# A change to a kernel

A Trainium2 kernel in raw Bass. Each change is traced through the code before it is run; then its result is given, and at the end why.

## The inputs

From the reference program:

~~~python
kernel_name = 'mk_seq_postln_d1_jaxref_r4_c9e7ab'
_drawn_inputs = setup_inputs
def setup_inputs(seed: int=0):
    np.random.seed(seed)
    _w = jnp.asarray
    def _L0_attn_setup():
        import jax, jax.numpy as jnp
        import numpy as np
        B, T, D_MODEL, D_STATE = (8, 512, 256, 64)
        key = jax.random.key(seed)
        ks = jax.random.split(key, 11)
        def lecun(k, shape):
            fan_in = shape[0]
            return jax.random.normal(k, shape, jnp.float32) / jnp.sqrt(jnp.float32(fan_in))
        return {'x': jax.random.normal(ks[0], (B, T, D_MODEL), jnp.float32), 'W_in': lecun(ks[1], (D_MODEL, D_STATE)), 'b_in': jnp.zeros((D_STATE,), jnp.float32), 'W_gate': lecun(ks[2], (D_MODEL, D_MODEL)), 'b_gate': jnp.zeros((D_MODEL,), jnp.float32), 'A': lecun(ks[3], (D_STATE, D_STATE)), 'Bm': lecun(ks[4], (D_STATE, D_STATE)), 'C': lecun(ks[5], (D_MODEL, D_STATE)), 'D': lecun(ks[6], (D_MODEL, D_STATE)), 'W_out': lecun(ks[7], (D_MODEL, D_MODEL)), 'b_out': jnp.zeros((D_MODEL,), jnp.float32)}
    _L0_attn_in = _L0_attn_setup()
    def _L0_ffn_setup():
        import jax, jax.numpy as jnp
        import numpy as np
        def _binarize(w):
            alpha = jax.lax.stop_gradient(jnp.mean(jnp.abs(w), axis=1, keepdims=True))
            bw = alpha * jnp.sign(w)
            return w + jax.lax.stop_gradient(bw - w)
        key = jax.random.key(seed)
        k1, k2, k3, k4, k5 = jax.random.split(key, 5)
        D, H = (256, 1024)
        x = jax.random.normal(k1, (64, 196, D), dtype=jnp.float32)
        w1 = jax.random.normal(k2, (H, D), dtype=jnp.float32) * 0.02
        b1 = jax.random.normal(k3, (H,), dtype=jnp.float32) * 0.02
        w2 = jax.random.normal(k4, (D, H), dtype=jnp.float32) * 0.02
        b2 = jax.random.normal(k5, (D,), dtype=jnp.float32) * 0.02
        return {'x': x, 'w1': w1, 'b1': b1, 'w2': w2, 'b2': b2}
    _L0_ffn_in = _L0_ffn_setup()
    _d = {'L0_attn_x': _L0_attn_in['x'], 'L0_attn_W_in': _L0_attn_in['W_in'], 'L0_attn_b_in': _L0_attn_in['b_in'], 'L0_attn_W_gate': _L0_attn_in['W_gate'], 'L0_attn_b_gate': _L0_attn_in['b_gate'], 'L0_attn_A': _L0_attn_in['A'], 'L0_attn_Bm': _L0_attn_in['Bm'], 'L0_attn_C': _L0_attn_in['C'], 'L0_attn_D': _L0_attn_in['D'], 'L0_attn_W_out': _L0_attn_in['W_out'], 'L0_attn_b_out': _L0_attn_in['b_out'], 'L0_ffn_w1': _L0_ffn_in['w1'], 'L0_ffn_b1': _L0_ffn_in['b1'], 'L0_ffn_w2': _L0_ffn_in['w2'], 'L0_ffn_b2': _L0_ffn_in['b2']}
    _x0 = _d['L0_attn_x']
    _d['L0_attn_x'] = jax.random.normal(jax.random.fold_in(jax.random.key(seed), 1), (2, 4096, 256), dtype=_x0.dtype)
    del _x0
    return _d
def setup_inputs(seed=0):
    import zlib
    import numpy as np
    out = dict(_drawn_inputs(seed))
    spreads = {'L0_attn_b_in': (0.0, 0.52), 'L0_attn_b_gate': (0.0, 0.727), 'L0_attn_b_out': (0.0, 0.1)}
    factors = {'L0_ffn_b1': 8.0, 'L0_ffn_b2': 2.923}
    for name, (base, spread) in spreads.items():
        noise = np.random.default_rng([zlib.crc32(name.encode()), seed]).standard_normal(out[name].shape)
        drawn = base * np.exp(spread * noise) if base else spread * noise
        out[name] = jnp.asarray(drawn.astype(out[name].dtype))
    for name, factor in factors.items():
        out[name] = (out[name] * factor).astype(out[name].dtype)
    return out
~~~

## The kernel

This version passes the check below. Parts that the changes do not touch are left out, as marked.

~~~python
from contextlib import ExitStack
import concourse.bass as bass
from concourse import mybir
F32 = mybir.dt.float32
F16 = mybir.dt.float16
I32 = mybir.dt.int32
ALU = mybir.AluOpType
ACT = mybir.ActivationFunctionType
AX = mybir.AxisListType
P = 128
STEPS = 4
RING = 3
WARM_UP = 6
WARM = 40
LN_EPS = 1e-5
GUESS_TOLERANCE = 2.0 ** -18
X_SCALE = 1024.0
TOP = 2.0 ** 14
EXPONENT_BITS = 0x7F800000
def gated_rnn_ffn(nc, x, W_in, b_in, W_gate, b_gate, A, Bm, C, D, W_out, b_out, w1, b1, w2, b2, out):
    BATCH, T, DM = x.shape
    NS = A.shape[0]
    H = w1.shape[0]
    KD = DM // P
    HC = H // P
    CHUNKS = P // BATCH
    L = T // CHUNKS
    NB = L // STEPS
    N = STEPS * P
    T0 = L - WARM
    B0 = T0 // STEPS
    LATE = 5
    GATED = NB - LATE
    PREP = 10
# ... lines 35 to 38 left out
    with ExitStack() as ctx:
        def sb(name, shape, dt=F32):
            return ctx.enter_context(nc.sbuf_tensor(name, shape, dt))
        def sem(name):
            return ctx.enter_context(nc.semaphore(name))
        xT = sb("xT", [P, NB, KD, N])
        gT = sb("gT", [P, NB, KD, N])
        hu = sb("hu", [P, L + 1, P])
        w_in = sb("w_in", [P, KD, P])
        w_gate = sb("w_gate", [P, KD, DM])
        w_out = sb("w_out", [P, KD, DM])
        w_rec = sb("w_rec", [P, NS])
        cd_t = sb("cd_t", [P, DM])
        w1s = sb("w1s", [P, KD, H], F16)
# ... lines 53 to 63 left out
        small = sb("small", [P, 32])
        neg_half = sb("neg_half", [P, STEPS])
        flag_i = sb("flag_i", [1, 1], I32)
        ysT = sb("ysT", [P, KD, N])
        x_load = sb("x_load", [P, STEPS, DM])
        x1_rows = sb("x1_rows", [P, STEPS, DM])
        g32 = sb("g32", [P, 2, N])
        hid = sb("hid", [P, 4, 2, N], F16)
        fin = sb("fin", [P, STEPS, DM])
        stats = sb("stats", [P, 2, STEPS, 6])
        moments = sb("moments", [P, 2, STEPS, 2])
        rstd = sb("rstd", [P, 2, STEPS])
        bank = [ctx.enter_context(nc.psum_tensor(f"bank{i}", [P, N], F32)) for i in range(8)]
# ... lines 77 to 80 left out
        s_wc = sem("late_weights_in")
# ... lines 82 to 104 left out
        s_prep = sem("prep_chain")
# ... lines 106 to 119 left out
        s_ymm = sem("y_product")
        s_t = sem("gated_y_ready")
        s_ys = sem("ys_ready")
        s_omm = sem("out_product")
        s_xl = sem("x_reloaded")
        s_xb = sem("x_plus_bias_ready")
        s_ln = sem("norm_chain")
# ... lines 127 to 139 left out
        s_f2 = sem("ffn_product")
# ... lines 141 to 144 left out
        def xrow_buf(slot):
            return gT[:, slot].rearrange("p k n -> p (k n)").rearrange("p (s d) -> p s d", d=DM)
        def rows_of(buf, n):
            return buf[:, n].rearrange("p k n -> p (k n)").rearrange("p (s d) -> p s d", d=DM)
        x1T = xT[:, :, :, :].rearrange("p b k n -> p b (k n)").bitcast(F16).rearrange(
            "p b (h s k r) -> p b h s k r", h=2, s=STEPS, k=KD)
        STAGED = 4
        w1_stage = gT[:, NB - 2:NB].rearrange("p b k n -> p (b k n)").rearrange("p (j d) -> p j d", d=DM)
        w2_stage = gT[:, NB - STAGED:NB - 2].rearrange("p b k n -> p (b k n)").rearrange("p (k h) -> p k h", k=KD)
        w1_sgn = hid[:, 0:2].rearrange("p a b n -> p (a b n)").rearrange("p (j d) -> p j d", d=DM)
        w2_sgn = hid[:, 2:4].rearrange("p a b n -> p (a b n)").rearrange("p (k h) -> p k h", k=KD)
        neg_w1 = ysT[:, :, :].rearrange("p k n -> p (k n)").bitcast(F16).rearrange("p (j d) -> p j d", d=DM)
        neg_w2 = fin[:, :, :].rearrange("p a b -> p (a b)").bitcast(F16).rearrange("p (k h) -> p k h", k=KD)
        cd_stage = x1_rows[:, 0:1, :].rearrange("p a (k n) -> p (a k) n", k=KD)
        diag = x1_rows[:, 1:2, :].rearrange("p a (k n) -> p (a k) n", k=KD)
        end_state = hu[0:NS, L, :].rearrange("p (b c) -> p b c", b=BATCH)[:, :, 0:CHUNKS - 1]
        guess = hu[0:NS, 0, :].rearrange("p (b c) -> p b c", b=BATCH)[:, :, 1:CHUNKS]
        gap = x_load[0:NS, 0, 0:P - BATCH].rearrange("p (b c) -> p b c", b=BATCH)
# ... lines 163 to 169 left out
        hid_scale = small[:, 13:14]
        bound_pow = small[:, 14:15]
        abs_b1 = small[:, 16:16 + HC]
        def apart(eng):
            eng.wait_ge(s_const, 3)
        block = ctx.enter_context(nc.Block())
        @block.sync
        def _(sp):
            for s in range(STEPS):
                sp.dma_start(xrow_buf(0)[:, s, :], x_rows[:, T0 + s, :]).then_inc(s_x0[s], 16)
            for o in range(1, RING):
                sp.dma_start(xrow_buf(o), x_rows[:, T0 + o * STEPS:T0 + (o + 1) * STEPS, :]).then_inc(s_xin[o], 16)
            with sp.Fori(0, (NB - 1 - B0) // RING - 1) as i:
                for q in range(RING):
                    sp.wait_ge(s_xt, i * (RING * STEPS) + (q + 1) * STEPS)
                    sp.dma_start(xrow_buf(q), x_rows[:, bass.ds(i * (RING * STEPS) + (T0 + (RING + q) * STEPS), STEPS), :]
                                 ).then_inc(s_xin[q], 16)
            for o in range(NB - B0 - 1, NB):
                block_o = (B0 + o) % NB
                sp.wait_ge(s_xt, (o - RING + 1) * STEPS)
                sp.dma_start(xrow_buf(o % RING), x_rows[:, block_o * STEPS:(block_o + 1) * STEPS, :]
                             ).then_inc(s_xin[o % RING], 16)
            sp.dma_start(w1_stage, w1.rearrange("(p j) d -> p j d", j=HC)).then_inc(s_w12, 16)
            sp.dma_start(w2_stage, w2.rearrange("(k p) h -> p k h", p=P)).then_inc(s_w12, 16)
            sp.wait_ge(s_done, 1)
            sp.dma_start(x_load[:, :, :], x_rows[:, 0:STEPS, :]).then_inc(s_xl, 16)
            for n in range(1, 4):
                sp.wait_ge(s_xb, n)
                sp.dma_start(x_load[:, :, :], x_rows[:, n * STEPS:(n + 1) * STEPS, :]).then_inc(s_xl, 16)
            with sp.Fori(0, NB - 4) as i:
                sp.wait_ge(s_or, i + 1)
                sp.dma_start(out_rows[:, bass.ds(i * STEPS, STEPS), :], rows_of(gT, i)).then_inc(s_st, 16)
                sp.wait_ge(s_xb, i + 4)
                sp.dma_start(x_load[:, :, :], x_rows[:, bass.ds((i + 4) * STEPS, STEPS), :]).then_inc(s_xl, 16)
            for n in range(NB - 4, NB - 1):
                sp.wait_ge(s_or, n + 1)
                sp.dma_start(out_rows[:, n * STEPS:(n + 1) * STEPS, :], rows_of(gT, n)).then_inc(s_st, 16)
            for pair in range(2):
                sp.wait_ge(s_or, NB + pair)
                at = L - STEPS + 2 * pair
                sp.dma_start(out_rows[:, at:at + 2, :], rows_of(gT, NB - 1)[:, 2 * pair:2 * pair + 2, :]).then_inc(s_st, 16)
            sp.wait_ge(s_st, 16 * (NB + 1))
        @block.gpsimd
        def _(pool):
# ... lines 214 to 223 left out
            pool.tensor_copy(ident16[:, :], ident[:, :]).then_inc(s_const, 1)
            pool.dma_start(cd_stage[:, :, 0:NS], C.rearrange("(k p) s -> p k s", p=P)).then_inc(s_wc, 16)
            pool.dma_start(cd_stage[:, :, NS:2 * NS], D.rearrange("(k p) s -> p k s", p=P)).then_inc(s_wc, 16)
            pool.dma_start(w_out[:, :, :], W_out.rearrange("(k p) m -> p k m", p=P)).then_inc(s_wc, 16)
            pool.dma_start(b1_col[:, :], b1.rearrange("(p j) -> p j", j=HC)).then_inc(s_wc, 16)
            pool.dma_start(half_b_out[:, :], b_out.partition_broadcast(P)).then_inc(s_wc, 16)
            pool.dma_start(b2_row[:, :], b2.partition_broadcast(P)).then_inc(s_wc, 16)
            def align(n, first=False):
                for s in range(STEPS):
                    if not (first and s == 0):
                        apart(pool)
                        pool.wait_ge(s_shift, n * STEPS + s)
                    pool.tensor_copy(hu[0:NS, bass.ds(n * STEPS + s, 1), :],
                                     hu[0:NS, bass.ds(n * STEPS + s + 1, 1), :]).then_inc(s_shift, 1)
            def mix(n, first=False):
                for m in range(KD):
                    if m == 0 and not first:
                        apart(pool)
                        pool.wait_ge(s_omm, n * 2)
                    pool.wait_ge(s_t, n * KD + m + 1)
                    pool.tensor_tensor(ysT[:, m, :], gT[:, n, m, :], xT[:, n, m, :], ALU.subtract).then_inc(s_ys, 1)
            def add_bias(n):
                apart(pool)
                pool.wait_ge(s_xl, n * 16 + 16)
                pool.tensor_tensor(x1_rows[:, :, :], x_load[:, :, :],
                                   half_b_out[:, None, :].broadcast_to([P, STEPS, DM]), ALU.add).then_inc(s_xb, 1)
            def residual(n):
                apart(pool)
                pool.wait_ge(s_x1, n * 2 + 2)
                pool.tensor_tensor(rows_of(gT, n), x1_rows[:, :, :],
                                   b2_row[:, None, :].broadcast_to([P, STEPS, DM]), ALU.add).then_inc(s_x1b, 1)
            def second_sum(n):
                apart(pool)
                pool.wait_ge(s_fin, n * STEPS + STEPS)
                pool.wait_ge(s_x1b, n + 1)
                pool.tensor_tensor(rows_of(gT, n), fin[:, :, :], rows_of(gT, n), ALU.add).then_inc(s_r2, 1)
            def first_rstd(n, pair):
                apart(pool)
                pool.wait_ge(s_v1, n * 2 + pair + 1)
                pool.tensor_tensor(rstd[:, 0, 2 * pair:2 * pair + 2], rstd[:, 0, 2 * pair:2 * pair + 2],
                                   neg_half[:, 0:2], ALU.pow).then_inc(s_rs1, 1)
            def second_rstd(n):
                apart(pool)
                pool.wait_ge(s_v2, n + 1)
                pool.tensor_tensor(rstd[:, 1, :], rstd[:, 1, :], neg_half[:, :], ALU.pow).then_inc(s_rs2, 1)
            def iteration(n, stage_a, final, last_a=False):
                if stage_a:
                    mix(n + 1)
                if final:
                    second_sum(n - 1)
                if stage_a:
                    if not last_a:
                        align(n + 2)
                    for pair in range(2):
                        first_rstd(n + 1, pair)
                if final:
                    second_rstd(n - 1)
                if stage_a:
                    residual(n + 1)
                    if not last_a:
                        pool.wait_ge(s_x1t, n * 2 + 4)
                        pool.wait_ge(s_x1b, n + 2)
                        add_bias(n + 2)
            pool.wait_ge(s_half, 1)
            pool.wait_ge(s_done, 1)
            align(0, first=True)
            pool.wait_ge(s_hb, 1)
            add_bias(0)
            mix(0, first=True)
            for pair in range(2):
                first_rstd(0, pair)
            align(1)
# ... lines 296 to 309 left out
        def _(act):
            act.dma_start(w_in[:, :, NS:P], W_in.rearrange("(k p) s -> p k s", p=P)).then_inc(s_win, 16)
            act.dma_start(b_in_col[NS:P, :], b_in.rearrange("(s a) -> s a", a=1)).then_inc(s_bin, 16)
            act.dma_start(w_rec[0:NS, :], A).then_inc(s_wrec, 16)
            act.dma_start(w_rec[NS:P, :], Bm).then_inc(s_wrec, 16)
            act.dma_start(w_gate[:, :, :], W_gate.rearrange("(k p) m -> p k m", p=P)).then_inc(s_wb, 16)
            act.dma_start(b_gate_col[:, :], b_gate.rearrange("(k p) -> p k", p=P),
                          allow_slow_non_contiguous=True).then_inc(s_wb, 16)
            act.wait_ge(s_const, 3)
            nc.scalar.activation(small[0:1, 28:29], ident[0:1, 0:1], ACT.Sigmoid)
# ... lines 320 to 324 left out
            def gate(j, m):
                act.wait_ge(s_gmm, j * KD + m + 1)
                nc.scalar.activation(gT[:, j, m, :], bank[m][:, :], ACT.Sigmoid,
                                     bias=b_gate_col[:, m:m + 1]).then_inc(s_g, 1)
            def sweep1_block(j, second, first):
                for s in range(STEPS):
                    act.wait_ge(s_scan, j * STEPS + (WARM + s + 1))
                    nc.scalar.activation(hu[0:NS, bass.ds(j * STEPS + s + 1, 1), :],
                                         bank[6 + s % 2][0:NS, None, 0:P], ACT.Tanh).then_inc(s_h, 1)
                    if s == 0 and second is not None:
                        gate(second, 1)
                    if s == 2 and first is not None:
                        gate(first, 0)
            act.wait_ge(s_wb, 32)
            with act.Fori(0, B0 - 1) as j:
                sweep1_block(j, None, None)
# ... lines 341 to 343 left out
            gate(GATED - 1, 1)
            act.wait_ge(s_sgn, 2)
            for n in (GATED, GATED + 1):
                for m in range(KD):
                    gate(n, m)
            act.wait_ge(s_flag, 1)
            differ = act.value_load(flag_i[0:1, 0:1], min_val=0, max_val=NS)
            with act.If(differ):
                with act.Fori(0, CHUNKS) as r:
                    with act.Fori(0, L // 2) as j:
                        for s in range(2):
                            act.wait_ge(s_rscan, r * L + j * 2 + s + 1)
                            nc.scalar.activation(hu[0:NS, bass.ds(j * 2 + s + 1, 1), :],
                                                 bank[6 + s][0:NS, None, 0:P], ACT.Tanh).then_inc(s_rh, 1)
            def x1_hi(n, pair):
                act.wait_ge(s_x1t, n * 2 + pair + 1)
                nc.scalar.activation(
                    x1T[:, n, 0, 2 * pair:2 * pair + 2].rearrange("p s k r -> p (s k r)"),
                    bank[6 + pair][:, :], ACT.Copy, scale=X_SCALE).then_inc(s_xhi, 1)
            def iteration(n, stage_a, first=False):
                for c in range(HC):
                    act.wait_ge(s_f1, n * HC + c + 1)
                    if not (first and c < 2):
                        act.wait_ge(s_hlo, n * HC + c - 1)
                    nc.scalar.activation(g32[:, c % 2, :], bank[4 + c % 2][:, :], ACT.Gelu, bias=b1_col[:, c:c + 1],
                                         scale=alpha1[:, c:c + 1]).then_inc(s_gelu, 1)
                    act.wait_ge(s_gelu, n * HC + c + 1)
                    if not (first and c < 4):
                        act.wait_ge(s_f2, n * HC + c - 3)
                    nc.scalar.activation(hid[:, c % 4, 0, :], g32[:, c % 2, :], ACT.Copy,
                                         scale=hid_scale[:, 0:1]).then_inc(s_hhi, 1)
                    if stage_a and c in (5, 6):
                        x1_hi(n + 1, c - 5)
            for n in range(GATED + 2, NB):
                if n == NB - 1:
                    x1_hi(0, 0)
                    x1_hi(0, 1)
                for m in range(KD):
                    gate(n, m)
            act.wait_ge(s_scale, 1)
            iteration(0, True, first=True)
            with act.Fori(1, NB - 1) as i:
# ... lines 386 to 388 left out
        def _(pe):
            def transpose_step(o, s, slot, wait_bank=True):
                if wait_bank:
                    pe.wait_ge(s_xtr, o * STEPS - STEPS + s + 1)
                for k in range(KD):
                    done = nc.tensor.transpose(bank[s][:, k * P:(k + 1) * P],
                                               xrow_buf(slot)[:, s, k * P:(k + 1) * P], ident[:, :])
                done.then_inc(s_xt, 1)
            def u_part(o, j, half, k, wait_bank=True):
                if k == 0:
                    pe.wait_ge(s_xtr, o * STEPS + 2 * half + 2)
                    if wait_bank:
                        pe.wait_ge(s_u, o * 2 - 2 + half + 1)
                done = nc.tensor.matmul(bank[4 + half][:, 0:N // 2], w_in[:, k, :],
                                        xT[:, j, k, half * (N // 2):(half + 1) * (N // 2)],
                                        start=(k == 0), stop=(k == KD - 1))
                if k == KD - 1:
                    done.then_inc(s_umm, 1)
            def scan_step(t, parity, done_sem):
                nc.tensor.matmul(bank[6 + parity][0:NS, 0:P], w_rec[:, :], hu[:, t, :],
                                 start=True, stop=True).then_inc(done_sem, 1)
            def arrived(o):
                return 16 * (o // RING + (1 if o % RING else 0))
# ... lines 412 to 441 left out
            def sweep0_block(o, q, nxt, loads2):
                j = o + B0
                for s in range(STEPS):
                    pe.wait_ge(s_u, o * 2 + s // 2 + 1)
                    pe.wait_ge(s_h, o * STEPS + s + 1)
                    scan_step(j * STEPS + s, s % 2, s_scan)
                    feed(s, o + 1, nxt, (q + 1) % RING, (q + 2) % RING, loads2)
# ... lines 449 to 452 left out
            def gate_product(j, m, k, first=False):
                if k == 0 and not first:
                    pe.wait_ge(s_g, j * KD - KD + m + 1)
                done = nc.tensor.matmul(bank[m][:, :], w_gate[:, k, m * P:(m + 1) * P], xT[:, j, k, :],
                                        start=(k == 0), stop=(k == KD - 1))
                if k == KD - 1:
                    done.then_inc(s_gmm, 1)
            def gate_block(j):
                for m in range(KD):
                    for k in range(KD):
                        gate_product(j, m, k)
            pe.wait_ge(s_guess, 1)
            def sweep1_step(j, s):
                pe.wait_ge(s_h, j * STEPS + (1 + WARM + s))
                scan_step(j * STEPS + s, s % 2, s_scan)
# ... lines 468 to 478 left out
            def gated_block(j, beside=None):
                for s in range(STEPS):
                    sweep1_step(j, s)
                    gate_product(j - (B0 - 1), s // 2, s % 2)
                    if beside is not None:
                        beside(s)
# ... lines 485 to 528 left out
            pe.wait_ge(s_cmp, 3)
            nc.tensor.matmul(bank[6][0:1, 0:1], gap_flag, x_load[0:NS, 1, 0:1], start=True, stop=True).then_inc(s_cnt, 1)
            gate_block(GATED + 1)
            pe.wait_ge(s_flag, 1)
            differ = pe.value_load(flag_i[0:1, 0:1], min_val=0, max_val=NS)
            with pe.If(differ):
                with pe.Fori(0, CHUNKS) as r:
                    with pe.Fori(0, L // 2) as j:
                        for s in range(2):
                            pe.wait_ge(s_rh, r * (L + 1) + j * 2 + s + 1)
                            scan_step(j * 2 + s, s, s_rscan)
            def y_products(n, first=False):
                pe.wait_ge(s_shift, n * STEPS + STEPS)
                if not first:
                    pe.wait_ge(s_xlo, n * 2)
                for m in range(KD):
                    nc.tensor.matmul(bank[6 + m][:, :], cd_t[:, m * P:(m + 1) * P],
                                     hu[:, bass.ds(n * STEPS, STEPS), :].rearrange("p s r -> p (s r)"),
                                     start=True, stop=True).then_inc(s_ymm, 1)
            def out_products(n, pair):
                if pair == 0:
                    pe.wait_ge(s_ys, n * KD + KD)
                for e in range(2):
                    tile = 2 * pair + e
                    for k in range(KD):
                        done = nc.tensor.matmul(bank[6 + pair][:, e * DM:(e + 1) * DM],
                                                ysT[:, k, tile * P:(tile + 1) * P], w_out[:, k, :],
                                                start=(k == 0), stop=(k == KD - 1))
                done.then_inc(s_omm, 1)
            def x1_transposes(n, pair):
                pe.wait_ge(s_x1, n * 2 + pair + 1)
                for e in range(2):
                    for k in range(KD):
                        at = (e * KD + k) * P
                        done = nc.tensor.transpose(bank[6 + pair][:, at:at + P],
                                                   x1_rows[:, 2 * pair + e, k * P:(k + 1) * P], ident[:, :])
                done.then_inc(s_x1t, 1)
            def hidden(n, c, first=False):
                if c == 0:
                    pe.wait_ge(s_xlo, n * 2 + 2)
                if not (first and c < 2):
                    pe.wait_ge(s_gelu, n * HC + c - 1)
                for k in range(KD):
                    for part in range(2):
                        done = nc.tensor.matmul(bank[4 + c % 2][:, :], w1s[:, k, c * P:(c + 1) * P],
                                                x1T[:, n, part, :, k, :],
                                                start=(k == 0 and part == 0), stop=(k == KD - 1 and part == 1))
                done.then_inc(s_f1, 1)
            def ffn_out(n, c, first=False):
                pe.wait_ge(s_hlo, n * HC + c + 1)
                for tile in range(STEPS):
                    if c == 0 and not first:
                        pe.wait_ge(s_fin, n * STEPS - (STEPS - 1) + tile)
                    for part in range(2):
                        done = nc.tensor.matmul(bank[tile][:, 0:DM], hid[:, c % 4, part, tile * P:(tile + 1) * P],
                                                w2s[:, c, :], start=(c == 0 and part == 0),
                                                stop=(c == HC - 1 and part == 1))
                done.then_inc(s_f2, 1)
            def iteration(n, stage_a, first=False):
                for c in range(HC):
                    hidden(n, c, first)
                    if c == 0:
                        if stage_a:
                            y_products(n + 1)
                        if not first:
                            ffn_out(n - 1, HC - 1)
                    if c >= 2:
                        ffn_out(n, c - 2, first)
                    if stage_a and c in (2, 3):
                        out_products(n + 1, c - 2)
                    if stage_a and c in (5, 6):
                        x1_transposes(n + 1, c - 5)
                ffn_out(n, HC - 2)
            y_products(0, first=True)
            gate_block(GATED + 2)
            for pair in range(2):
                out_products(0, pair)
# ... lines 606 to 617 left out
        def _(dve):
            def x_out(o, j, s):
                dve.wait_ge(s_xt, o * STEPS + s + 1)
                nc.vector.tensor_copy(xT[:, j, :, s * P:(s + 1) * P],
                                      bank[s][:, 0:DM].rearrange("p (k r) -> p k r", k=KD)).then_inc(s_xtr, 1)
            def u_out(o, j, half):
                dve.wait_ge(s_umm, o * 2 + half + 1)
                nc.vector.tensor_scalar(
                    hu[NS:P, bass.ds(j * STEPS + half * 2, 2), :],
                    bank[4 + half][NS:P, 0:N // 2].rearrange("p (s r) -> p s r", r=P),
                    b_in_col[NS:P, :], None, ALU.add).then_inc(s_u, 1)
            x_out(0, B0, 0)
            x_out(0, B0, 1)
# ... lines 631 to 635 left out
            def take(o, j):
                for s in range(STEPS):
                    x_out(o, j, s)
                for half in range(2):
                    u_out(o, j, half)
# ... lines 641 to 646 left out
            for j in range(1, B0):
                take(NB - B0 + j, j)
            dve.wait_ge(s_w12, 32)
            nc.vector.tensor_scalar(neg_w1, w1_stage, 0.0, None, ALU.is_lt)
            nc.vector.tensor_scalar(neg_w2, w2_stage, 0.0, None, ALU.is_lt)
            nc.vector.tensor_reduce(alpha1[:, :], w1_stage, AX.X, ALU.add, apply_absolute_value=True)
            nc.vector.tensor_reduce(alpha2[:, :], w2_stage, AX.X, ALU.add, apply_absolute_value=True).then_inc(s_prep, 1)
            dve.wait_ge(s_prep, 1)
            nc.vector.scalar_tensor_tensor(out=w1_sgn, in0=w1_stage, scalar=0.0, in1=neg_w1, op0=ALU.is_gt,
                                           op1=ALU.subtract).then_inc(s_sgn, 1)
            nc.vector.scalar_tensor_tensor(out=w2_sgn, in0=w2_stage, scalar=0.0, in1=neg_w2, op0=ALU.is_gt,
                                           op1=ALU.subtract).then_inc(s_sgn, 1)
            dve.wait_ge(s_const, 3)
            dve.wait_ge(s_wc, 96)
            for k in range(KD):
                nc.vector.tensor_scalar(diag[:, k, :], ident[:, :], alpha2[:, k:k + 1], 1.0 / H, ALU.mult,
                                        ALU.mult).then_inc(s_dg, 1)
            nc.vector.scalar_tensor_tensor(out=abs_b1, in0=b1_col[:, :], scalar=-1.0, in1=b1_col[:, :], op0=ALU.mult,
                                           op1=ALU.max).then_inc(s_prep, 1)
            dve.wait_ge(s_prep, 2)
            nc.vector.tensor_tensor(bound, alpha1[:, :], abs_b1, ALU.add).then_inc(s_prep, 1)
            dve.wait_ge(s_prep, 3)
            nc.vector.tensor_reduce(bound_max, bound, AX.X, ALU.max).then_inc(s_prep, 1)
            nc.vector.tensor_scalar(alpha1[:, :], alpha1[:, :], 1.0 / (DM * X_SCALE), None, ALU.mult).then_inc(s_prep, 1)
            def keep_x(j):
                dve.wait_ge(s_g, j * KD + KD)
                nc.vector.scalar_tensor_tensor(
                    out=xT[:, j].rearrange("p k n -> p (k n)"), in0=gT[:, j].rearrange("p k n -> p (k n)"),
                    scalar=-1.0, in1=xT[:, j].rearrange("p k n -> p (k n)"), op0=ALU.add,
                    op1=ALU.mult).then_inc(s_gx, 1)
            with dve.Fori(0, PREP - B0) as j:
                keep_x(j)
            for w in range(4):
# ... lines 680 to 683 left out
                else:
                    nc.vector.tensor_copy(w2s[:, (w - 2) * 4:(w - 1) * 4, :].rearrange("p j d -> p (j d)"),
                                          src).then_inc(s_wt, 1)
            nc.vector.tensor_scalar(half_b_out[:, :], half_b_out[:, :], 0.5, None, ALU.mult).then_inc(s_hb, 1)
            dve.wait_ge(s_cdp, 1)
            nc.vector.tensor_copy(cd_t[:, :], bank[2][:, 0:DM]).then_inc(s_cd, 1)
            dve.wait_ge(s_mt, 1)
            nc.vector.tensor_reduce(bound_all, bank[4][0:1, 0:P], AX.X, ALU.max).then_inc(s_m1, 1)
            dve.wait_ge(s_mb, 1)
            nc.vector.tensor_scalar(bound_pow, bank[5][:, 0:1], 2.0 ** -100, None, ALU.max).then_inc(s_prep, 1)
            dve.wait_ge(s_prep, 6)
            nc.vector.tensor_single_scalar(bound_pow.bitcast(I32), bound_pow.bitcast(I32), EXPONENT_BITS,
                                           ALU.bitwise_and).then_inc(s_prep, 1)
            dve.wait_ge(s_prep, 7)
            nc.vector.tensor_scalar(inv_scale, bound_pow, 1.0 / TOP, None, ALU.mult).then_inc(s_prep, 1)
            dve.wait_ge(s_prep, 8)
            nc.vector.reciprocal(hid_scale, inv_scale).then_inc(s_prep, 1)
            dve.wait_ge(s_a2p, 1)
            nc.vector.tensor_scalar(alpha2_row[:, :], bank[3][:, 0:DM], inv_scale, None, ALU.mult).then_inc(s_a2, 1)
            with dve.Fori(PREP - B0, GATED - 1) as j:
                keep_x(j)
            dve.wait_ge(s_h, 1 + WARM + L)
            nc.vector.tensor_tensor(gap, end_state, guess, ALU.subtract).then_inc(s_cmp, 1)
            dve.wait_ge(s_cmp, 1)
            nc.vector.tensor_reduce(gap_max, gap, AX.XY, ALU.max, apply_absolute_value=True).then_inc(s_cmp, 1)
            dve.wait_ge(s_cmp, 2)
            nc.vector.tensor_scalar(gap_flag, gap_max, GUESS_TOLERANCE, None, ALU.is_gt).then_inc(s_cmp, 1)
            dve.wait_ge(s_cnt, 1)
            nc.vector.tensor_copy(flag_i[:, :], bank[6][0:1, 0:1]).then_inc(s_flag, 1)
# ... lines 713 to 722 left out
            def gate_y(n, m):
                dve.wait_ge(s_ymm, n * KD + m + 1)
                nc.vector.tensor_tensor(gT[:, n, m, :], bank[6 + m][:, :], gT[:, n, m, :], ALU.mult).then_inc(s_t, 1)
            PER = 9
            def first_sum(n, pair):
                dve.wait_ge(s_omm, n * 2 + pair + 1)
                dve.wait_ge(s_xb, n + 1)
                for e in range(2):
                    t = 2 * pair + e
                    done = nc.vector.scalar_tensor_tensor(out=x1_rows[:, t, :], in0=x1_rows[:, t, :], scalar=2.0,
                                                          in1=bank[6 + pair][:, e * DM:(e + 1) * DM], op0=ALU.mult,
                                                          op1=ALU.add)
                done.then_inc(s_ln, 1)
            def spread(which, rows, tiles):
                for t in tiles:
                    done = nc.vector.bn_stats(stats[:, which, t, :], rows[:, t, :])
                done.then_inc(s_ln, 1)
            def mean_and_variance(which, tiles):
                for t in tiles:
                    done = nc.vector.bn_aggr(moments[:, which, t, :], stats[:, which, t, :])
                done.then_inc(s_ln, 1)
            def add_eps(which, tiles, done_sem):
                lo, hi = tiles[0], tiles[-1] + 1
                nc.vector.tensor_scalar(rstd[:, which, lo:hi], moments[:, which, lo:hi, 1], LN_EPS, None,
                                        ALU.add).then_inc(done_sem, 1)
            def normalise(which, rows, tiles, done_sem):
                for t in tiles:
                    done = nc.vector.tensor_scalar(rows[:, t, :], rows[:, t, :], moments[:, which, t, 0:1],
                                                   rstd[:, which, t:t + 1], ALU.subtract, ALU.mult)
                done.then_inc(done_sem, 1)
            PAIRS = ((0, 1), (2, 3))
            ALL = (0, 1, 2, 3)
            def first_norm(n, pair):
                dve.wait_ge(s_rs1, n * 2 + pair + 1)
                normalise(0, x1_rows, PAIRS[pair], s_x1)
            def second_norm(n):
                dve.wait_ge(s_rs2, n + 1)
                normalise(1, rows_of(gT, n), ALL, s_or)
            def x1_lo(n, pair):
                dve.wait_ge(s_xhi, n * 2 + pair + 1)
                nc.vector.scalar_tensor_tensor(
                    out=x1T[:, n, 1, 2 * pair:2 * pair + 2].rearrange("p s k r -> p (s k r)"),
                    in0=bank[6 + pair][:, :], scalar=X_SCALE,
                    in1=x1T[:, n, 0, 2 * pair:2 * pair + 2].rearrange("p s k r -> p (s k r)"),
                    op0=ALU.mult, op1=ALU.subtract).then_inc(s_xlo, 1)
            def hidden_lo(n, c):
                dve.wait_ge(s_hhi, n * HC + c + 1)
                nc.vector.scalar_tensor_tensor(out=hid[:, c % 4, 1, :], in0=g32[:, c % 2, :],
                                               scalar=hid_scale[:, 0:1], in1=hid[:, c % 4, 0, :], op0=ALU.mult,
                                               op1=ALU.subtract).then_inc(s_hlo, 1)
            def ffn_scale(n):
                dve.wait_ge(s_f2, n * HC + HC)
                for t in range(STEPS):
                    nc.vector.tensor_tensor(fin[:, t, :], bank[t][:, 0:DM], alpha2_row[:, :], ALU.mult).then_inc(s_fin, 1)
            def iteration(n, stage_a, final, store, base, kept=()):
                link = base
# ... lines 779 to 783 left out
                    gate_y(n + 1, 1)
                if final:
                    ffn_scale(n - 1)
                if store:
                    second_norm(n - 2)
                for late in kept:
                    keep_x(late)
                hidden_lo(n, 1)
                hidden_lo(n, 2)
                if stage_a:
                    first_sum(n + 1, 0)
                    link += 1
# ... lines 796 to 856 left out
                gate_y(0, m)
            keep_x(GATED)
            keep_x(GATED + 1)
            link = 0
            for pair in range(2):
                first_sum(0, pair)
                link += 1
# ... lines 864 to 882 left out
            last = rows_of(gT, NB - 1)
            dve.wait_ge(s_f2, NB * HC)
            for tiles in PAIRS:
                for t in tiles:
# ... lines 887 to 905 left out
_INS = ['L0_attn_x', 'L0_attn_W_in', 'L0_attn_b_in', 'L0_attn_W_gate', 'L0_attn_b_gate', 'L0_attn_A', 'L0_attn_Bm',
        'L0_attn_C', 'L0_attn_D', 'L0_attn_W_out', 'L0_attn_b_out', 'L0_ffn_w1', 'L0_ffn_b1', 'L0_ffn_w2', 'L0_ffn_b2']
def kernel(**inputs):
# ... lines 909 to 914 left out
    for name in _INS:
        a = _np.ascontiguousarray(inputs[name])
        arrays[f"in_{name}"] = a
        args.append(nc.dram_tensor(f"in_{name}", a.shape, _mybir.dt.from_np(a.dtype), kind="ExternalInput").ap())
    shape = arrays["in_L0_attn_x"].shape
    args.append(nc.dram_tensor("out_rows", shape, _mybir.dt.float32, kind="ExternalOutput").ap())
# ... lines 921 to 924 left out
~~~

## The check

Each version is built for the chip and then run in the instruction-level simulator with its race detector on. The run must end, and the outputs must be finite and agree with the reference within bounds. A version can fail by a data race, a semaphore race, a deadlock, NaN or inf, wrong values, a read of memory that it has not written, or a refusal by the build. The simulator fills memory that was never written with NaN and refuses most reads of bytes that still belong to an earlier tile.

## Change 1, to the kernel above

~~~diff
--- before.py
+++ after.py
@@ -3,6 +3,7 @@
 from concourse import mybir
 F32 = mybir.dt.float32
 F16 = mybir.dt.float16
+F32R = mybir.dt.float32r
 I32 = mybir.dt.int32
 ALU = mybir.AluOpType
 ACT = mybir.ActivationFunctionType
@@ -46,7 +47,8 @@
         hu = sb("hu", [P, L + 1, P])
         w_in = sb("w_in", [P, KD, P])
         w_gate = sb("w_gate", [P, KD, DM])
-        w_out = sb("w_out", [P, KD, DM])
+        w_out_hi = sb("w_out_hi", [P, KD, DM], F32R)
+        w_out_lo = sb("w_out_lo", [P, KD, DM], F32R)
         w_rec = sb("w_rec", [P, NS])
         cd_t = sb("cd_t", [P, DM])
         w1s = sb("w1s", [P, KD, H], F16)
@@ -64,11 +66,13 @@
         small = sb("small", [P, 32])
         neg_half = sb("neg_half", [P, STEPS])
         flag_i = sb("flag_i", [1, 1], I32)
-        ysT = sb("ysT", [P, KD, N])
-        x_load = sb("x_load", [P, STEPS, DM])
+        with nc.sbuf_tensor("neg_w1", [P, HC, DM], F16) as neg_w1, nc.sbuf_tensor("x_load", [P, STEPS, DM], F32) as x_load:
+            pass
+        ys_hi = sb("ys_hi", [P, KD, N], F32R)
+        ys_lo = sb("ys_lo", [P, KD, N], F32R)
         x1_rows = sb("x1_rows", [P, STEPS, DM])
         g32 = sb("g32", [P, 2, N])
-        hid = sb("hid", [P, 4, 2, N], F16)
+        hid = sb("hid", [P, 3, 2, N], F16)
         fin = sb("fin", [P, STEPS, DM])
         stats = sb("stats", [P, 2, STEPS, 6])
         moments = sb("moments", [P, 2, STEPS, 2])
@@ -120,6 +124,9 @@
         s_ymm = sem("y_product")
         s_t = sem("gated_y_ready")
         s_ys = sem("ys_ready")
+        s_yhi = sem("ys_hi_ready")
+        s_ylo = sem("ys_lo_ready")
+        s_wsplit = sem("w_out_parts_ready")
         s_omm = sem("out_product")
         s_xl = sem("x_reloaded")
         s_xb = sem("x_plus_bias_ready")
@@ -152,10 +159,10 @@
         w1_stage = gT[:, NB - 2:NB].rearrange("p b k n -> p (b k n)").rearrange("p (j d) -> p j d", d=DM)
         w2_stage = gT[:, NB - STAGED:NB - 2].rearrange("p b k n -> p (b k n)").rearrange("p (k h) -> p k h", k=KD)
         w1_sgn = hid[:, 0:2].rearrange("p a b n -> p (a b n)").rearrange("p (j d) -> p j d", d=DM)
-        w2_sgn = hid[:, 2:4].rearrange("p a b n -> p (a b n)").rearrange("p (k h) -> p k h", k=KD)
-        neg_w1 = ysT[:, :, :].rearrange("p k n -> p (k n)").bitcast(F16).rearrange("p (j d) -> p j d", d=DM)
+        w2_sgn = g32[:, :, :].rearrange("p a n -> p (a n)").bitcast(F16).rearrange("p (k h) -> p k h", k=KD)
         neg_w2 = fin[:, :, :].rearrange("p a b -> p (a b)").bitcast(F16).rearrange("p (k h) -> p k h", k=KD)
         cd_stage = x1_rows[:, 0:1, :].rearrange("p a (k n) -> p (a k) n", k=KD)
+        w_out_stage = x1_rows[:, 2:4, :]
         diag = x1_rows[:, 1:2, :].rearrange("p a (k n) -> p (a k) n", k=KD)
         end_state = hu[0:NS, L, :].rearrange("p (b c) -> p b c", b=BATCH)[:, :, 0:CHUNKS - 1]
         guess = hu[0:NS, 0, :].rearrange("p (b c) -> p b c", b=BATCH)[:, :, 1:CHUNKS]
@@ -194,12 +201,12 @@
             sp.wait_ge(s_done, 1)
             sp.dma_start(x_load[:, :, :], x_rows[:, 0:STEPS, :]).then_inc(s_xl, 16)
             for n in range(1, 4):
-                sp.wait_ge(s_xb, n)
+                sp.wait_ge(s_omm, n * 2)
                 sp.dma_start(x_load[:, :, :], x_rows[:, n * STEPS:(n + 1) * STEPS, :]).then_inc(s_xl, 16)
             with sp.Fori(0, NB - 4) as i:
                 sp.wait_ge(s_or, i + 1)
                 sp.dma_start(out_rows[:, bass.ds(i * STEPS, STEPS), :], rows_of(gT, i)).then_inc(s_st, 16)
-                sp.wait_ge(s_xb, i + 4)
+                sp.wait_ge(s_omm, i * 2 + 8)
                 sp.dma_start(x_load[:, :, :], x_rows[:, bass.ds((i + 4) * STEPS, STEPS), :]).then_inc(s_xl, 16)
             for n in range(NB - 4, NB - 1):
                 sp.wait_ge(s_or, n + 1)
@@ -224,7 +231,7 @@
             pool.tensor_copy(ident16[:, :], ident[:, :]).then_inc(s_const, 1)
             pool.dma_start(cd_stage[:, :, 0:NS], C.rearrange("(k p) s -> p k s", p=P)).then_inc(s_wc, 16)
             pool.dma_start(cd_stage[:, :, NS:2 * NS], D.rearrange("(k p) s -> p k s", p=P)).then_inc(s_wc, 16)
-            pool.dma_start(w_out[:, :, :], W_out.rearrange("(k p) m -> p k m", p=P)).then_inc(s_wc, 16)
+            pool.dma_start(w_out_stage, W_out.rearrange("(k p) m -> p k m", p=P)).then_inc(s_wc, 16)
             pool.dma_start(b1_col[:, :], b1.rearrange("(p j) -> p j", j=HC)).then_inc(s_wc, 16)
             pool.dma_start(half_b_out[:, :], b_out.partition_broadcast(P)).then_inc(s_wc, 16)
             pool.dma_start(b2_row[:, :], b2.partition_broadcast(P)).then_inc(s_wc, 16)
@@ -235,13 +242,11 @@
                         pool.wait_ge(s_shift, n * STEPS + s)
                     pool.tensor_copy(hu[0:NS, bass.ds(n * STEPS + s, 1), :],
                                      hu[0:NS, bass.ds(n * STEPS + s + 1, 1), :]).then_inc(s_shift, 1)
-            def mix(n, first=False):
+            def mix(n):
                 for m in range(KD):
-                    if m == 0 and not first:
-                        apart(pool)
-                        pool.wait_ge(s_omm, n * 2)
+                    apart(pool)
                     pool.wait_ge(s_t, n * KD + m + 1)
-                    pool.tensor_tensor(ysT[:, m, :], gT[:, n, m, :], xT[:, n, m, :], ALU.subtract).then_inc(s_ys, 1)
+                    pool.tensor_tensor(gT[:, n, m, :], gT[:, n, m, :], xT[:, n, m, :], ALU.subtract).then_inc(s_ys, 1)
             def add_bias(n):
                 apart(pool)
                 pool.wait_ge(s_xl, n * 16 + 16)
@@ -289,7 +294,7 @@
             align(0, first=True)
             pool.wait_ge(s_hb, 1)
             add_bias(0)
-            mix(0, first=True)
+            mix(0)
             for pair in range(2):
                 first_rstd(0, pair)
             align(1)
@@ -355,6 +360,11 @@
                             act.wait_ge(s_rscan, r * L + j * 2 + s + 1)
                             nc.scalar.activation(hu[0:NS, bass.ds(j * 2 + s + 1, 1), :],
                                                  bank[6 + s][0:NS, None, 0:P], ACT.Tanh).then_inc(s_rh, 1)
+            def ys_high(n, m, first=False):
+                act.wait_ge(s_ys, n * KD + m + 1)
+                if m == 0 and not first:
+                    act.wait_ge(s_omm, n * 2)
+                nc.scalar.activation(ys_hi[:, m, :], gT[:, n, m, :], ACT.Copy).then_inc(s_yhi, 1)
             def x1_hi(n, pair):
                 act.wait_ge(s_x1t, n * 2 + pair + 1)
                 nc.scalar.activation(
@@ -362,19 +372,24 @@
                     bank[6 + pair][:, :], ACT.Copy, scale=X_SCALE).then_inc(s_xhi, 1)
             def iteration(n, stage_a, first=False):
                 for c in range(HC):
+                    if stage_a and c in (1, 2):
+                        ys_high(n + 1, c - 1)
                     act.wait_ge(s_f1, n * HC + c + 1)
                     if not (first and c < 2):
                         act.wait_ge(s_hlo, n * HC + c - 1)
                     nc.scalar.activation(g32[:, c % 2, :], bank[4 + c % 2][:, :], ACT.Gelu, bias=b1_col[:, c:c + 1],
                                          scale=alpha1[:, c:c + 1]).then_inc(s_gelu, 1)
                     act.wait_ge(s_gelu, n * HC + c + 1)
-                    if not (first and c < 4):
-                        act.wait_ge(s_f2, n * HC + c - 3)
-                    nc.scalar.activation(hid[:, c % 4, 0, :], g32[:, c % 2, :], ACT.Copy,
+                    if not (first and c < 3):
+                        act.wait_ge(s_f2, n * HC + (-1, 0, 0)[c] if c < 3 else n * HC + c - 2)
+                    nc.scalar.activation(hid[:, c % 3, 0, :], g32[:, c % 2, :], ACT.Copy,
                                          scale=hid_scale[:, 0:1]).then_inc(s_hhi, 1)
                     if stage_a and c in (5, 6):
                         x1_hi(n + 1, c - 5)
             for n in range(GATED + 2, NB):
+                if n == GATED + 3:
+                    for m in range(KD):
+                        ys_high(0, m, first=True)
                 if n == NB - 1:
                     x1_hi(0, 0)
                     x1_hi(0, 1)
@@ -546,14 +561,16 @@
                                      hu[:, bass.ds(n * STEPS, STEPS), :].rearrange("p s r -> p (s r)"),
                                      start=True, stop=True).then_inc(s_ymm, 1)
             def out_products(n, pair):
-                if pair == 0:
-                    pe.wait_ge(s_ys, n * KD + KD)
+                pe.wait_ge(s_ylo, n * KD + KD)
                 for e in range(2):
                     tile = 2 * pair + e
-                    for k in range(KD):
-                        done = nc.tensor.matmul(bank[6 + pair][:, e * DM:(e + 1) * DM],
-                                                ysT[:, k, tile * P:(tile + 1) * P], w_out[:, k, :],
-                                                start=(k == 0), stop=(k == KD - 1))
+                    rows = slice(tile * P, (tile + 1) * P)
+                    parts = [(ys, w, k) for k in range(KD)
+                             for ys, w in ((ys_hi[:, k, rows], w_out_hi), (ys_hi[:, k, rows], w_out_lo),
+                                           (ys_lo[:, k, rows], w_out_hi))]
+                    for i, (ys, w, k) in enumerate(parts):
+                        done = nc.tensor.matmul(bank[6 + pair][:, e * DM:(e + 1) * DM], ys, w[:, k, :],
+                                                start=(i == 0), stop=(i == len(parts) - 1))
                 done.then_inc(s_omm, 1)
             def x1_transposes(n, pair):
                 pe.wait_ge(s_x1, n * 2 + pair + 1)
@@ -580,7 +597,7 @@
                     if c == 0 and not first:
                         pe.wait_ge(s_fin, n * STEPS - (STEPS - 1) + tile)
                     for part in range(2):
-                        done = nc.tensor.matmul(bank[tile][:, 0:DM], hid[:, c % 4, part, tile * P:(tile + 1) * P],
+                        done = nc.tensor.matmul(bank[tile][:, 0:DM], hid[:, c % 3, part, tile * P:(tile + 1) * P],
                                                 w2s[:, c, :], start=(c == 0 and part == 0),
                                                 stop=(c == HC - 1 and part == 1))
                 done.then_inc(s_f2, 1)
@@ -594,11 +611,12 @@
                             ffn_out(n - 1, HC - 1)
                     if c >= 2:
                         ffn_out(n, c - 2, first)
-                    if stage_a and c in (2, 3):
-                        out_products(n + 1, c - 2)
+                    if stage_a and c in (3, 4):
+                        out_products(n + 1, c - 3)
                     if stage_a and c in (5, 6):
                         x1_transposes(n + 1, c - 5)
                 ffn_out(n, HC - 2)
+            pe.wait_ge(s_wsplit, 1)
             y_products(0, first=True)
             gate_block(GATED + 2)
             for pair in range(2):
@@ -647,12 +665,12 @@
             for j in range(1, B0):
                 take(NB - B0 + j, j)
             dve.wait_ge(s_w12, 32)
-            nc.vector.tensor_scalar(neg_w1, w1_stage, 0.0, None, ALU.is_lt)
+            nc.vector.tensor_scalar(neg_w1[:, :, :], w1_stage, 0.0, None, ALU.is_lt)
             nc.vector.tensor_scalar(neg_w2, w2_stage, 0.0, None, ALU.is_lt)
             nc.vector.tensor_reduce(alpha1[:, :], w1_stage, AX.X, ALU.add, apply_absolute_value=True)
             nc.vector.tensor_reduce(alpha2[:, :], w2_stage, AX.X, ALU.add, apply_absolute_value=True).then_inc(s_prep, 1)
             dve.wait_ge(s_prep, 1)
-            nc.vector.scalar_tensor_tensor(out=w1_sgn, in0=w1_stage, scalar=0.0, in1=neg_w1, op0=ALU.is_gt,
+            nc.vector.scalar_tensor_tensor(out=w1_sgn, in0=w1_stage, scalar=0.0, in1=neg_w1[:, :, :], op0=ALU.is_gt,
                                            op1=ALU.subtract).then_inc(s_sgn, 1)
             nc.vector.scalar_tensor_tensor(out=w2_sgn, in0=w2_stage, scalar=0.0, in1=neg_w2, op0=ALU.is_gt,
                                            op1=ALU.subtract).then_inc(s_sgn, 1)
@@ -668,6 +686,10 @@
             dve.wait_ge(s_prep, 3)
             nc.vector.tensor_reduce(bound_max, bound, AX.X, ALU.max).then_inc(s_prep, 1)
             nc.vector.tensor_scalar(alpha1[:, :], alpha1[:, :], 1.0 / (DM * X_SCALE), None, ALU.mult).then_inc(s_prep, 1)
+            dve.wait_ge(s_wc, 96)
+            nc.vector.tensor_copy(w_out_hi[:, :, :], w_out_stage.rearrange("p k m -> p k m")).then_inc(s_prep, 1)
+            dve.wait_ge(s_prep, 6)
+            nc.vector.tensor_tensor(w_out_lo[:, :, :], w_out_stage, w_out_hi[:, :, :].bitcast(F32), ALU.subtract).then_inc(s_wsplit, 1)
             def keep_x(j):
                 dve.wait_ge(s_g, j * KD + KD)
                 nc.vector.scalar_tensor_tensor(
@@ -691,12 +713,12 @@
             nc.vector.tensor_reduce(bound_all, bank[4][0:1, 0:P], AX.X, ALU.max).then_inc(s_m1, 1)
             dve.wait_ge(s_mb, 1)
             nc.vector.tensor_scalar(bound_pow, bank[5][:, 0:1], 2.0 ** -100, None, ALU.max).then_inc(s_prep, 1)
-            dve.wait_ge(s_prep, 6)
+            dve.wait_ge(s_prep, 7)
             nc.vector.tensor_single_scalar(bound_pow.bitcast(I32), bound_pow.bitcast(I32), EXPONENT_BITS,
                                            ALU.bitwise_and).then_inc(s_prep, 1)
-            dve.wait_ge(s_prep, 7)
+            dve.wait_ge(s_prep, 8)
             nc.vector.tensor_scalar(inv_scale, bound_pow, 1.0 / TOP, None, ALU.mult).then_inc(s_prep, 1)
-            dve.wait_ge(s_prep, 8)
+            dve.wait_ge(s_prep, 9)
             nc.vector.reciprocal(hid_scale, inv_scale).then_inc(s_prep, 1)
             dve.wait_ge(s_a2p, 1)
             nc.vector.tensor_scalar(alpha2_row[:, :], bank[3][:, 0:DM], inv_scale, None, ALU.mult).then_inc(s_a2, 1)
@@ -723,6 +745,11 @@
             def gate_y(n, m):
                 dve.wait_ge(s_ymm, n * KD + m + 1)
                 nc.vector.tensor_tensor(gT[:, n, m, :], bank[6 + m][:, :], gT[:, n, m, :], ALU.mult).then_inc(s_t, 1)
+            def ys_low(n, m):
+                dve.wait_ge(s_yhi, n * KD + m + 1)
+                dve.wait_ge(s_xb, n + 1)
+                nc.vector.tensor_tensor(ys_lo[:, m, :], gT[:, n, m, :], ys_hi[:, m, :].bitcast(F32),
+                                        ALU.subtract).then_inc(s_ylo, 1)
             PER = 9
             def first_sum(n, pair):
                 dve.wait_ge(s_omm, n * 2 + pair + 1)
@@ -767,8 +794,8 @@
                     op0=ALU.mult, op1=ALU.subtract).then_inc(s_xlo, 1)
             def hidden_lo(n, c):
                 dve.wait_ge(s_hhi, n * HC + c + 1)
-                nc.vector.scalar_tensor_tensor(out=hid[:, c % 4, 1, :], in0=g32[:, c % 2, :],
-                                               scalar=hid_scale[:, 0:1], in1=hid[:, c % 4, 0, :], op0=ALU.mult,
+                nc.vector.scalar_tensor_tensor(out=hid[:, c % 3, 1, :], in0=g32[:, c % 2, :],
+                                               scalar=hid_scale[:, 0:1], in1=hid[:, c % 3, 0, :], op0=ALU.mult,
                                                op1=ALU.subtract).then_inc(s_hlo, 1)
             def ffn_scale(n):
                 dve.wait_ge(s_f2, n * HC + HC)
@@ -784,11 +811,15 @@
                     gate_y(n + 1, 1)
                 if final:
                     ffn_scale(n - 1)
+                if stage_a:
+                    ys_low(n + 1, 0)
                 if store:
                     second_norm(n - 2)
                 for late in kept:
                     keep_x(late)
                 hidden_lo(n, 1)
+                if stage_a:
+                    ys_low(n + 1, 1)
                 hidden_lo(n, 2)
                 if stage_a:
                     first_sum(n + 1, 0)
@@ -857,6 +888,8 @@
                 gate_y(0, m)
             keep_x(GATED)
             keep_x(GATED + 1)
+            for m in range(KD):
+                ys_low(0, m)
             link = 0
             for pair in range(2):
                 first_sum(0, pair)
~~~

### Trace

1. Hunks, in order.
 - F32R is added. `w_out` becomes `w_out_hi` and `w_out_lo`. `ysT` goes; `neg_w1` and `x_load` are opened and closed, then `ys_hi` and `ys_lo` are opened. `hid` goes from 4 slots to 3.
 - Semaphores `s_yhi`, `s_ylo`, `s_wsplit` are new. `w2_sgn` moves to `g32`, and `w_out_stage` is `x1_rows[:, 2:4]`.
 - sp: the x_load reloads wait on `s_omm`. Pool: W_out is staged; `mix` works in place in gT.
 - act: `ys_high`, plus new `hid` waits. PE: three-part out product at c = 3, 4, and `s_wsplit`.
 - DVE: the W_out split, `s_prep` constants raised by one, and `ys_low`.

2. Space. `w_out` was 2·256·4 = 2048 B per partition; the two parts are 4096, so +2048. `hid` goes from 4·2·512·2 = 8192 to 6144, so −2048. `ysT` + `x_load` was 8192, and `ys_hi` + `ys_lo` is 8192. The net is zero.

3. Overlay. `neg_w1` is 8·256·2 = 4096 B and `x_load` is 4·256·4 = 4096 B. With both released, `ys_hi` and `ys_lo`, 4096 B each, fit the same two places: `ys_hi` over `neg_w1`, `ys_lo` over `x_load`. Does that make a hazard on `neg_w1`? Its last reader is the `w1_sgn` instruction, which raises `s_sgn`; act executes `act.wait_ge(s_sgn, 2)` before any `ys_high`. Closed.

4. `x_load` against `ys_lo`, four orders.
 - Before `ys_low(n)` writes, `add_bias(n)` must have read: `dve.wait_ge(s_xb, n + 1)` holds that.
 - Before block n loads, `out_products(n-1)` must have read `ys_lo`. For n = 1 the wait is `s_omm` ≥ 2, and both pairs of block 0 add 2. In the loop, block i+4 waits i·2+8, blocks 0 to i+3 complete.
 - The DMA must also follow `add_bias(n-1)`: `s_omm` follows `s_ylo`, which follows `s_xb`.
 - `ys_low(n+1)` must follow `out_products(n)`: `s_xb` ≥ n+2 needs `s_xl`, whose DMA waited for `s_omm` ≥ 2n+2.
 The `gap` data lies there too, but the first load waits `s_done`, and `ys_low(0)` needs that load. Only one load is in flight, so `s_xl` is not filled by a later DMA.

5. W_out split. The DMA fills rows 2:4 of `x1_rows`; `cd_stage` and `diag` hold 0 and 1. It is the third of six on `s_wc`, and DVE waits for 96, all of them. `w_out_hi` is read back after `s_prep` ≥ 6. Counts: 1 (alpha), 2 (abs), 3 (bound), 4 (max), 5 (alpha1), 6 (hi). Then `bound_pow` is 7, the mask 8, `inv_scale` 9, and the waits 7, 8, 9 match. Any `s_prep` wait in left-out lines cannot be checked.
 Does `add_bias(0)` overwrite rows 2:4 early? It waits `s_hb`, raised by a later instruction on the VectorE queue; the Trainium skill's PSUM page calls that queue strict FIFO, and many waited VectorE instructions lie between, among them the `s_prep` chain. PE waits `s_wsplit` before any `out_products`.

6. F32R legality. Both operands of every out matmul are F32R and were written through F32R outputs: ACT Copy, `tensor_copy`, and two subtracts. Reads for the differences are bitcast to F32, the same width. The output is fp32 in half a bank (256 columns), with start on part 0 and stop on part 5 of 6. hi·hi + hi·lo + lo·hi drops only the lo·lo term. Two pairs of tiles in one bank are sequential groups, each complete before the next opens.

7. `mix` in place. gT[n, m] is written by `gate_y`, which raises `s_t`, then rewritten by Pool, which raises `s_ys`. `ys_high` waits `s_ys`; `ys_low` waits `s_yhi`. `residual(n)` later overwrites gT[n], but waits `s_x1`, which follows `first_sum`, `s_omm`, then `s_ylo`. The removed `s_omm` wait protected `ysT`; now `ys_high` carries it at m == 0, before either half of `ys_hi` is rewritten. `out_products` overwrites banks 6 and 7 after `s_ylo` = 2n+2, which implies both `gate_y` reads of those banks.

8. `hid` with three slots. Within a block, c reuses c−3: the wait n·8+c−2 means `ffn_out(n, c-3)` is complete. Across blocks, c=0 reuses slot 0 of c=6: n·8−1 = (n−1)·8+7 covers it. c=1 reuses slot 1 of c=7: n·8 covers it. c=2 reuses slot 2 of c=5: covered by n·8. On the first trip, c<3 finds unused slots, the `w1_sgn` contents aside; those are consumed on PE before `hidden(0,0)`, as the weights must be built first. The same order covers `w2_sgn` in `g32`.

9. Deadlock inside an iteration. Act c=0 needs `ffn_out(n-1,6)`, issued at the end of PE's previous iteration. At c=1 act waits `mix(n+1,0)`, which needs `y_products(n+1)`, issued after `hidden(n,0)`. The c=1 `hid` copy needs `ffn_out(n-1,7)`, next on PE. DVE runs `ffn_scale(n-1)`, `ys_low(n+1,0)`, `hidden_lo(n,1)`, `ys_low(n+1,1)`. The last needs act's c=2 `ys_high`, which precedes Gelu 2. At c=3 PE needs Gelu 1 and `hidden_lo(n,1)`, then `s_ylo`; all are available. At c=4 it needs Gelu 2 and `hidden_lo(n,2)`, which DVE issues before `first_sum(n+1,0)`. Copy 5 needs `ffn_out(n,2)` at PE c=4; copy 6 needs `ffn_out(n,3)`, issued at c=5 before the transposes. No circle appears in the printed order; DVE's later order is partly left out.

10. Does the reload hold up Pool? `add_bias(n+2)` is Pool's last act in iteration n; it needs `out_products(n+1)`, fed by that iteration's `mix`. `ys_low(n+2)` falls in the next DVE iteration. Sp's `s_or` ≥ i+1 comes from DVE iteration i+2, where block i+4 is wanted. No circle.

11. Prologue. PE: `y_products(0)`, `gate_block(GATED + 2)`, `out_products(0)`. Act passes gate GATED+2, then `ys_high(0)` at GATED+3, before its gates. DVE's `keep_x(GATED)` and `keep_x(GATED + 1)` need only earlier gates, so `ys_low(0)` is reached. Tail: `stage_a` guards both new helpers, so the last block handled is NB−1.

12. Weighing. No printed line shows a fault. The riskiest access is `ys_lo` over `x_load`, closed by `dve.wait_ge(s_xb, n + 1)` one way and `sp.wait_ge(s_omm, i * 2 + 8)` the other. The remaining doubt is unseen `s_prep` waits and DVE order. The forecast is a pass.

Verdict before the run: it passes the check (chance of passing: 77 in 100).

### Result

The version passed the check.

## Why change 1 passed

A near version was refused by the build:

~~~text
AssertionError: a register-held lhsT / LDWEIGHTS address is not supported with float32r operands
  line 403, in gated_rnn_ffn: @block.tensor
  line 632, in _: iteration(i, True)
  line 615, in iteration: out_products(n + 1, c - 3)
  line 572, in out_products: done = nc.tensor.matmul(bank[6 + pair][:, e * DM:(e + 1) * DM], ys, w[:, k, :],
~~~

From that version to this one (the hunks that bear on the fault; 2 others are left out):

~~~diff
--- before.py
+++ after.py
@@ -67,6 +67,8 @@
         neg_half = sb("neg_half", [P, STEPS])
         flag_i = sb("flag_i", [1, 1], I32)
+        with nc.sbuf_tensor("neg_w1", [P, HC, DM], F16) as neg_w1, nc.sbuf_tensor("x_load", [P, STEPS, DM], F32) as x_load:
+            pass
         ys_hi = sb("ys_hi", [P, KD, N], F32R)
-        x_load = sb("x_load", [P, STEPS, DM])
+        ys_lo = sb("ys_lo", [P, KD, N], F32R)
         x1_rows = sb("x1_rows", [P, STEPS, DM])
         g32 = sb("g32", [P, 2, N])
@@ -154,5 +156,4 @@
         x1T = xT[:, :, :, :].rearrange("p b k n -> p b (k n)").bitcast(F16).rearrange(
             "p b (h s k r) -> p b h s k r", h=2, s=STEPS, k=KD)
-        ys_lo = xT[:, :, :, :].bitcast(F32R)
         STAGED = 4
         w1_stage = gT[:, NB - 2:NB].rearrange("p b k n -> p (b k n)").rearrange("p (j d) -> p j d", d=DM)
@@ -202,10 +202,10 @@
             sp.dma_start(x_load[:, :, :], x_rows[:, 0:STEPS, :]).then_inc(s_xl, 16)
             for n in range(1, 4):
-                sp.wait_ge(s_xb, n)
+                sp.wait_ge(s_omm, n * 2)
                 sp.dma_start(x_load[:, :, :], x_rows[:, n * STEPS:(n + 1) * STEPS, :]).then_inc(s_xl, 16)
             with sp.Fori(0, NB - 4) as i:
                 sp.wait_ge(s_or, i + 1)
                 sp.dma_start(out_rows[:, bass.ds(i * STEPS, STEPS), :], rows_of(gT, i)).then_inc(s_st, 16)
-                sp.wait_ge(s_xb, i + 4)
+                sp.wait_ge(s_omm, i * 2 + 8)
                 sp.dma_start(x_load[:, :, :], x_rows[:, bass.ds((i + 4) * STEPS, STEPS), :]).then_inc(s_xl, 16)
             for n in range(NB - 4, NB - 1):
@@ -568,5 +568,5 @@
                     parts = [(ys, w, k) for k in range(KD)
                              for ys, w in ((ys_hi[:, k, rows], w_out_hi), (ys_hi[:, k, rows], w_out_lo),
-                                           (ys_lo[:, n, k, rows], w_out_hi))]
+                                           (ys_lo[:, k, rows], w_out_hi))]
                     for i, (ys, w, k) in enumerate(parts):
                         done = nc.tensor.matmul(bank[6 + pair][:, e * DM:(e + 1) * DM], ys, w[:, k, :],
@@ -748,5 +748,6 @@
             def ys_low(n, m):
                 dve.wait_ge(s_yhi, n * KD + m + 1)
-                nc.vector.tensor_tensor(ys_lo[:, n, m, :], gT[:, n, m, :], ys_hi[:, m, :].bitcast(F32),
+                dve.wait_ge(s_xb, n + 1)
+                nc.vector.tensor_tensor(ys_lo[:, m, :], gT[:, n, m, :], ys_hi[:, m, :].bitcast(F32),
                                         ALU.subtract).then_inc(s_ylo, 1)
             PER = 9
~~~

The easiest place to break was the stationary operand of the new float32r products. The builder's rule, which comes from the message, is that "a register-held lhsT / LDWEIGHTS address is not supported with float32r operands".

In the near version `ys_lo` was a view of `xT`, and `out_products` passed `ys_lo[:, n, k, rows]` as lhsT. The traceback enters through `iteration(i, True)`, so `n` came from the loop register and the address was held in a register.

In this version `ys_lo = sb("ys_lo", [P, KD, N], F32R)` is a buffer of its own and the operand is `ys_lo[:, k, rows]`. There `k` and `rows` are Python constants, as they are for `ys_hi`, so all three stationary addresses are fixed.

That buffer takes the place of `x_load`, and this sharing comes with one new wait and two changed ones. `dve.wait_ge(s_xb, n + 1)` keeps `ys_low` from writing before `add_bias(n)` has read. `sp.wait_ge(s_omm, n * 2)`, with `sp.wait_ge(s_omm, i * 2 + 8)` in the loop, keeps the reload behind the products that read `ys_lo`. What happens without those waits is not run.

On a chip. No chip run of this version is shown, and a pass in the simulator leaves that open.

The trace in hindsight. The forecast was right. Steps 3 and 4 close the overlay of `x_load` and `ys_lo`; step 6 checks the float32r operands by dtype and writer but never asks whether the lhsT address is fixed, the point on which the near version was refused.

Step 5 is false in one clause: the `s_prep` chain does not lie between the split and the raise of `s_hb`. Its increments 1 to 6 and the wait for 6 come before the `w_out_lo` subtract, and `bound_pow` and the rest come after `half_b_out`; what lies between is the `keep_x` loop and the `for w in range(4)` copies. Step 6 miscounts in "Two pairs of tiles in one bank": `bank[6 + pair]` holds the two tiles of one pair.

Step 5's unseen `s_prep` waits and step 9's later DVE order rested on left-out lines; the simulator pass settles both for this run.

To carry over. When a matmul moves to float32r, check that every stationary operand's address is fixed when the kernel is built, above all inside a device loop: the builder refuses an index held in a register.
